# Two-layer decoder with attention, selective scans, gated FFN and mixture of experts

A Trainium2 kernel in Tile, and a series of changes to it. Each change is traced through the code, then its result is given.

The kernel keeps the activations of 1024 tokens in one SBUF tile `x` and runs two decoder layers over it. Layer 0 uses softcapped windowed attention and a feed-forward block, layer 1 uses causal attention and 32 gated experts, and both have a selective scan. TensorE projects and transposes into PSUM tiles of one bank each, VectorE and ScalarE evacuate them, GpSimd takes part of the elementwise work, and DMAs bring weights and broadcast rows. In the last phase Python generators (`states`, `moes`) interleave the trace of scan, attention and expert work. Pools with fixed slots per tag, together with the dependencies the framework records between accesses, order writes, reads and slot reuse.

## The inputs

The reference program's inputs, by name, type and shape:

~~~text
x: float32 [4, 256, 256]
ctx_1024: float32 [4, 256, 128]
L0_attn_Wq: float32 [256, 256]
L0_attn_Wk: float32 [64, 256]
L0_attn_Wv: float32 [64, 256]
L0_attn_Wo: float32 [256, 256]
L0_xattn_in_proj_w: float32 [256, 128]
L0_xattn_conv_w: float32 [256, 1, 4]
L0_xattn_conv_b: float32 [256]
L0_xattn_x_proj_w: float32 [40, 256]
L0_xattn_dt_proj_w: float32 [256, 8]
L0_xattn_dt_proj_b: float32 [256]
L0_xattn_A_log: float32 [256, 16]
L0_xattn_D: float32 [256]
L0_ffn_gate_w: float32 [704, 256]
L0_ffn_up_w: float32 [704, 256]
L0_ffn_down_w: float32 [256, 704]
L0_ffn_gate_s: float32 [704]
L0_ffn_up_s: float32 [704]
L0_ffn_down_s: float32 [256]
L1_attn_w_qkv: float32 [3072, 256]
L1_attn_w_o: float32 [256, 2048]
L1_attn_qn_g: float32 [128]
L1_attn_qn_b: float32 [128]
L1_attn_kn_g: float32 [128]
L1_attn_kn_b: float32 [128]
L1_xattn_in_proj_w: float32 [256, 128]
L1_xattn_conv_w: float32 [256, 4]
L1_xattn_conv_b: float32 [256]
L1_xattn_x_proj_w: float32 [40, 256]
L1_xattn_dt_proj_w: float32 [256, 8]
L1_xattn_dt_proj_b: float32 [256]
L1_xattn_A_log: float32 [256, 16]
L1_xattn_D: float32 [256]
L1_ffn_Wr: float32 [32, 256]
L1_ffn_br: float32 [32]
L1_ffn_W1: float32 [32, 128, 256]
L1_ffn_W2: float32 [32, 256, 128]
L1_ffn_Ws1: float32 [256, 256]
L1_ffn_Ws2: float32 [256, 256]
~~~

## The kernel

This version passes the check below. Parts that the changes do not touch are left out, as marked.

~~~python
import itertools
import math
from contextlib import ExitStack, nullcontext
import concourse.bass as bass
import concourse.tile as tile
from concourse import mybir
from concourse.masks import make_identity
from concourse._compat import with_exitstack
F32 = mybir.dt.float32
BF16 = mybir.dt.bfloat16
I32 = mybir.dt.int32
AF = mybir.ActivationFunctionType
ALU = mybir.AluOpType
AX = mybir.AxisListType
P = 128
B, S, HID = 4, 256, 256
NT = B * S // P
TOK = B * S
M_CONVW, M_CONVB, M_DTB, M_D, M_ALOG, M_COLS = 0, 8, 10, 12, 14, 46
P_GATES, P_UPS, P_COLS = 2 * M_COLS, 2 * M_COLS + 6, 2 * M_COLS + 12
R_DOWNS, R_BR, R_QG, R_QB, R_KG, R_KB, R_COLS = 0, 256, 288, 416, 544, 672, 800
C_COS0, C_SIN0, C_MASK0, C_COS1, C_SIN1, C_MASK1, C_COLS = 0, 64, 128, 512, 768, 1024, 1408
INTER = 704
NEAR = 192
NIC = 6
NH1, NKV1, D1 = 16, 4, 128
NE, EM = 32, 128
NEG = -1.0e30
SOFTCAP = 30.0
E_LOW = math.exp(-SOFTCAP)
# ... lines 31 to 58 left out
):
    nc = tc.nc
    mm = nc.tensor.matmul
    cpool = ctx.enter_context(tc.tile_pool(name="cpool", bufs=1))
    small = ctx.enter_context(tc.tile_pool(name="small", bufs=4))
    work = ctx.enter_context(tc.tile_pool(name="work", bufs=2))
    def ps(pool):
        return pool.tile([P, 512], F32, tag="ps", name="ps")
    def psum_pools(stack, **bufs):
        return [
            stack.enter_context(tc.tile_pool(name=n, bufs=k, space=bass.MemoryType.PSUM))
            for n, k in bufs.items()
        ]
    x = cpool.tile([P, NT, HID], F32, name="x")
    x_tok = x_in.rearrange("(t p) d -> p t d", p=P)
    cst1 = cpool.tile([P, C_COLS - C_COS1], F32, name="cst1")
    row = cpool.tile([P, R_COLS - R_BR], F32, name="row")
    wqkv1 = cpool.tile([P, 2, 3072], F32, name="wqkv1")
    ident = cpool.tile([P, P], F32, name="ident")
    make_identity(nc, ident)
    nhalf = cpool.tile([P, 24], F32, name="nhalf")
    nc.gpsimd.memset(nhalf, -0.5)
    dpool = ctx.enter_context(tc.tile_pool(name="dpool", bufs=1, space=bass.MemoryType.DRAM))
    for b in range(B):
        nc.sync.dma_start(out=x[:, 2 * b : 2 * b + 2, :], in_=x_tok[:, 2 * b : 2 * b + 2, :])
    def rsqrt_steps(v, n):
        r_ = small.tile([P, n], F32, tag=f"rs_r{n}", name="rs_r")
        t_ = small.tile([P, n], F32, tag=f"rs_t{n}", name="rs_t")
        nc.vector.tensor_scalar(
            r_.bitcast(I32), v.bitcast(I32), -0.5, float(0x5F3759DF), ALU.mult, ALU.add
        )
        for _ in range(3):
            nc.vector.tensor_mul(t_, r_, r_)
            nc.vector.tensor_mul(t_, t_, v)
            nc.vector.tensor_scalar(t_, t_, -0.5, 1.5, ALU.mult, ALU.add)
            nc.vector.tensor_mul(r_, r_, t_)
        return r_
    def ln_stats(srcs):
        n = len(srcs)
        mv = small.tile([P, n, 2], F32, tag="ln_mv", name="ln_mv")
        for i, s in enumerate(srcs):
            st = small.tile([P, 6], F32, tag="ln_st", name="ln_st")
            nc.vector.bn_stats(st, s)
            nc.vector.bn_aggr(mv[:, i, :], st)
        rs = small.tile([P, n], F32, tag="ln_rs", name="ln_rs")
        nb = small.tile([P, n], F32, tag="ln_nb", name="ln_nb")
# ... lines 105 to 109 left out
    def ln_transposed(b, dst, pool):
        nb, rs = ln_stats([x[:, 2 * b + c, :] for c in range(2)])
        pt = ps(pool)
        for c in range(2):
            xn = work.tile([P, HID], F32, tag="xn", name="xn")
            nc.scalar.activation(
                xn, x[:, 2 * b + c, :], AF.Identity, bias=nb[:, c : c + 1], scale=rs[:, c : c + 1]
            )
            for f in range(2):
                nc.tensor.transpose(
                    pt[:, f * 256 + c * P : f * 256 + (c + 1) * P], xn[:, f * P : (f + 1) * P], ident
                )
        nc.scalar.copy(dst, pt.rearrange("p (f t) -> p f t", f=2))
    front = ctx.enter_context(tc.tile_pool(name="front", bufs=1))
    scan = ctx.enter_context(tc.tile_pool(name="scan", bufs=3))
    y_of, loads = {}, []
    def mamba_front(l, bp, pool):
        taps, xproj, dtproj = mw[l]
        o = l * M_COLS
        u = front.tile([P, 2, 512], F32, tag="u", name="u")
        dt = front.tile([P, 2, 512], F32, tag=f"dt{bp}", name="dt")
        du = front.tile([P, 2, 512], F32, tag=f"du{bp}", name="du")
        y = front.tile([P, 2, 512], F32, tag=f"y{bp}", name="y")
        xdbl = front.tile([40, 512], F32, tag="xdbl", name="xdbl")
        negA = front.tile([P, 32], F32, tag="negA", name="negA", bufs=2)
        bc = dpool.tile([32, 512], F32, name=f"bc{l}{bp}")
# ... lines 136 to 169 left out
    def mamba_scan(parts, psd, psy=None):
        dt, du, y, negA, bc = parts
        def row_of(r, name):
            t_ = scan.tile([P, 512], F32, tag=name, name=name)
            loads.append(nc.sync.dma_start(out=t_, in_=bc[r : r + 1, :].to_broadcast([P, 512])).ins)
            return t_
        def state(n, c, bt, ct):
            a = c * 16 + n
            h = psd.tile([P, 512], F32, tag="ps", name="h")
            nc.scalar.activation(h, dt[:, c, :], AF.Exp, scale=negA[:, a : a + 1])
            db = scan.tile([P, 512], F32, tag="db", name="db")
            nc.gpsimd.tensor_mul(db, bt, du[:, c, :])
            nc.vector.tensor_tensor_scan(h, h, db, 0.0, ALU.mult, ALU.add)
            hc = scan.tile([P, 512], F32, tag="hc", name="hc")
            nc.vector.tensor_mul(hc, h, ct)
            return hc
# ... lines 186 to 192 left out
        for c in range(2):
# ... lines 194 to 201 left out
            nc.vector.tensor_add(y[:, c, :], y[:, c, :], yp)
    def run(gen, steps=99):
        for _ in range(steps):
            if next(gen, "end") == "end":
                break
    def mamba_gate(l, b, pool):
        nb, rs = ln_stats([x[:, 2 * b + c, :] for c in range(2)])
        pt = ps(pool)
        for c in range(2):
            sz = work.tile([P, S], F32, tag="sz", name="sz")
            nc.scalar.activation(
                sz, x[:, 2 * b + c, :], AF.Silu, bias=nb[:, c : c + 1], scale=rs[:, c : c + 1]
            )
            yg = work.tile([P, S], F32, tag="yg", name="yg")
            nc.vector.tensor_mul(yg, y_of[l, b // 2][:, c, (b % 2) * S : (b % 2 + 1) * S], sz)
            for lh in range(2):
                nc.tensor.transpose(
                    pt[:, lh * 256 + c * P : lh * 256 + (c + 1) * P],
                    yg[:, lh * P : (lh + 1) * P],
                    ident,
                )
        xb = x[:, 2 * b : 2 * b + 2, :]
        nc.vector.tensor_add(xb, xb, pt.rearrange("p (t d) -> p t d", t=2))
    stage_a = ctx.enter_context(ExitStack())
    mp = stage_a.enter_context(tc.tile_pool(name="mp", bufs=1))
    par = mp.tile([P, P_COLS], F32, name="par")
    ctxT = mp.tile([P, B, S + 3], F32, name="ctxT")
# ... lines 229 to 234 left out
    ):
        inproj = mp.tile([P, 256], F32, name=f"inproj{l}")
        xproj = mp.tile([P, 2, 40], F32, name=f"xproj{l}")
        dtproj = mp.tile([8, 256], F32, name=f"dtproj{l}")
        nc.scalar.dma_start(out=inproj, in_=i_)
        nc.scalar.dma_start(out=xproj, in_=x_)
        nc.scalar.dma_start(out=dtproj, in_=d_)
        mw.append([inproj, xproj, dtproj])
    ones = mp.tile([P, P], F32, name="ones")
    nc.gpsimd.memset(ones, 1.0)
    pa, pb, pc, psd, psy, pf = psum_pools(stage_a, pa=1, pb=2, pc=1, psd=2, psy=1, pf=1)
    def conv_taps(l):
        diag = mp.tile([P, 4, 2, P], F32, tag="diag", name="diag")
        taps = mp.tile([P, 4, 256], F32, name=f"taps{l}")
        w = par[:, l * M_COLS + M_CONVW : l * M_COLS + M_CONVW + 8].rearrange("p (c k) -> p k c", k=4)
        nc.vector.tensor_mul(
            diag,
            ident.unsqueeze(1).unsqueeze(1).to_broadcast([P, 4, 2, P]),
            w.unsqueeze(3).to_broadcast([P, 4, 2, P]),
        )
        for k in range(0, 4, 2):
            pw = ps(pf)
            mm(pw, lhsT=ones, rhs=diag[:, k : k + 2].rearrange("p k c e -> p (k c e)"), start=True, stop=True)
            nc.vector.tensor_mul(
                taps[:, k : k + 2, :],
                pw.rearrange("p (k e) -> p k e", k=2),
                mw[l][0].unsqueeze(1).to_broadcast([P, 2, 256]),
            )
        mw[l][0] = taps
    with ExitStack() as ph:
        wp = ph.enter_context(tc.tile_pool(name="a0w", bufs=1))
        ap = ph.enter_context(tc.tile_pool(name="a0", bufs=2))
        cst = wp.tile([P, C_COS1], F32, name="cst0")
        nc.scalar.dma_start(out=cst, in_=consts[:, 0:C_COS1])
        wqkv0 = wp.tile([P, 2, 384], F32, name="wqkv0")
        nc.sync.dma_start(out=wqkv0, in_=wqkv0_in)
        wo0 = wp.tile([P, 2, HID], F32, name="wo0")
        nc.sync.dma_start(out=wo0, in_=wo0_in)
        e_low = wp.tile([P, P], F32, name="e_low")
        nc.gpsimd.memset(e_low, E_LOW)
        far = wp.tile([P, 320], BF16, name="far")
        identb = wp.tile([P, P], BF16, name="identb")
        nc.vector.tensor_copy(identb, ident)
        for lo, hi, m in ((0, NEAR, 0), (NEAR, 320, 256)):
            src = cst[:, C_MASK0 + m : C_MASK0 + m + hi - lo]
            nc.vector.tensor_scalar(far[:, lo:hi], src, 1.0, 500.0, ALU.subtract, ALU.mult)
        prs = []
        for k in range(2):
            prs.append(wp.tile([P, 4, 384], F32, name=f"pr{k}"))
            nc.gpsimd.memset(prs[k][:, :, NEAR:256], E_LOW)
        def head0(b):
            xnT = work.tile([P, 2, S], F32, tag="xnT", name="xnT")
            ln_transposed(b, xnT, pa)
            r = ap.tile([P, 2, 12, 32], F32, tag="r", name="r")
            rr = ap.tile([P, 2, 10, 32], F32, tag="rr", name="rr")
            for c in range(2):
                pq = ps(pa)
                for f in range(2):
# ... lines 293 to 298 left out
                    )
                cos = cst[:, C_COS0 + 32 * c : C_COS0 + 32 * c + 32]
                sin = cst[:, C_SIN0 + 32 * c : C_SIN0 + 32 * c + 32]
                q3 = pq[:, 0:320].rearrange("p (h d) -> p h d", d=32)
                nc.vector.tensor_mul(r[:, c, 0:10, :], q3, cos.unsqueeze(1).to_broadcast([P, 10, 32]))
                nc.vector.tensor_mul(
                    rr[:, c].rearrange("p h (two d) -> p h two d", two=2),
                    pq[:, 0:320].rearrange("p (h two d) -> p h two d", two=2, d=16)[:, :, ::-1, :],
                    sin.rearrange("p (two d) -> p two d", two=2).unsqueeze(1).to_broadcast([P, 10, 2, 16]),
                )
                nc.scalar.copy(
                    r[:, c, 10:12, :], pq[:, 320:384].rearrange("p (h d) -> p h d", d=32)
                )
            nc.vector.tensor_add(r[:, :, 0:10, :], r[:, :, 0:10, :], rr)
            rf = r.rearrange("p c h d -> p (c h) d")
            mean = small.tile([P, 24], F32, tag="a0_mean", name="a0_mean")
            nc.vector.tensor_reduce(mean, rf, AX.X, ALU.add)
            nc.vector.scalar_tensor_tensor(
                rf, mean.unsqueeze(2).to_broadcast([P, 24, 32]), -1.0 / 32, rf, ALU.mult, ALU.add
            )
            sq = ap.tile([P, 24, 32], F32, tag="sq", name="sq")
            nc.scalar.activation(sq, rf, AF.Square)
            rs = small.tile([P, 2, 12], F32, tag="a0_rs", name="a0_rs")
            rs24 = rs.rearrange("p c h -> p (c h)")
            nc.vector.tensor_reduce(rs24, sq, AX.X, ALU.add)
            nc.vector.tensor_scalar(rs24, rs24, 1.0 / 32, 1e-6, ALU.mult, ALU.add)
            rs = rsqrt_steps(rs24, 24).rearrange("p (c h) -> p c h", c=2)
            qn = ap.tile([P, 2, 8, 32], F32, tag="qn", name="qn")
            krep = ap.tile([P, 2, 2, 4, 32], F32, tag="krep", name="krep")
            vn = ap.tile([P, 2, 2, 33], F32, tag="vn", name="vn")
            nc.gpsimd.memset(vn[:, :, :, 32:33], 1.0)
            nc.vector.tensor_mul(
                qn, r[:, :, 0:8, :], rs[:, :, 0:8].unsqueeze(3).to_broadcast([P, 2, 8, 32])
            )
            nc.vector.tensor_mul(
                vn[:, :, :, 0:32], r[:, :, 10:12, :], rs[:, :, 10:12].unsqueeze(3).to_broadcast([P, 2, 2, 32])
            )
            for c in range(2):
                nc.gpsimd.tensor_mul(
                    krep[:, c],
                    r[:, c, 8:10, :].unsqueeze(2).to_broadcast([P, 2, 4, 32]),
                    rs[:, c, 8:10].unsqueeze(2).unsqueeze(3).to_broadcast([P, 2, 4, 32]),
                )
            return qn, krep, vn
        def tail0(b, qn, krep, vn):
            qkT = ap.tile([P, 4, S], F32, tag="qkT", name="qkT")
# ... lines 345 to 360 left out
            at = ap.tile([P, 2, 8, 32], F32, tag="at", name="at")
            for g in range(2):
# ... lines 363 to 388 left out
                mm(
                    po4[:, 0],
                    lhsT=e_low,
                    rhs=vn[:, 1, g, :].unsqueeze(1).to_broadcast([P, 4, 33]),
                    start=True,
                    stop=False,
# ... lines 395 to 400 left out
                rden = small.tile([P, 2, 4], F32, tag="rden", name="rden")
# ... lines 402 to 407 left out
            attnT = ap.tile([P, 2, S], F32, tag="attnT", name="attnT")
# ... lines 409 to 447 left out
    wmean = cpool.tile([P, 2, 20], F32, name="wmean")
# ... lines 449 to 452 left out
    with ExitStack() as ph:
        wp = ph.enter_context(tc.tile_pool(name="f0w", bufs=1))
        fp = ph.enter_context(tc.tile_pool(name="f0", bufs=2))
        downs = wp.tile([P, HID], F32, name="downs")
        nc.sync.dma_start(out=downs, in_=rows[:, R_DOWNS : R_DOWNS + HID].to_broadcast([P, HID]))
        gw = wp.tile([P, 2, INTER], F32, name="gw")
        nc.sync.dma_start(out=gw, in_=gate_in)
        uw = wp.tile([P, 2, INTER], F32, name="uw")
        nc.sync.dma_start(out=uw, in_=up_in)
        dw = wp.tile([P, NIC, HID], F32, name="dw")
# ... lines 463 to 466 left out
        for hf in range(2):
            if hf == 1:
                run(s01)
            xnT = wp.tile([P, 2, 512], F32, tag="f_xnT", name="f_xnT")
# ... lines 471 to 473 left out
            hT = wp.tile([P, NIC, 512], F32, tag="hT", name="hT")
            for ic in range(NIC):
# ... lines 476 to 486 left out
                sg = fp.tile([P, 512], F32, tag="sg", name="sg")
# ... lines 488 to 514 left out
    with ExitStack() as ph:
        wp = ph.enter_context(tc.tile_pool(name="a1w", bufs=1))
        ap = ph.enter_context(tc.tile_pool(name="a1", bufs=2))
        ps_q, ps_s, ps_t, ps_o, psd = psum_pools(ph, ps_q=2, ps_s=1, ps_t=2, ps_o=1, psd1=2)
        scans = [mamba_scan(p, psd) for p in scans]
        wo1 = wp.tile([P, NH1, HID], F32, name="wo1")
        nc.sync.dma_start(out=wo1, in_=wo1_in)
        tabs = []
        for gcol, bcol in ((R_QG, R_QB), (R_KG, R_KB)):
            g_ = row[:, gcol - R_BR : gcol - R_BR + D1]
            b_ = row[:, bcol - R_BR : bcol - R_BR + D1]
            cg = wp.tile([P, 2, D1], F32, name=f"cg{gcol}")
            sg = wp.tile([P, 2, D1], F32, name=f"sg{gcol}")
            bt = wp.tile([P, 2, D1], F32, name=f"bt{gcol}")
            bs = wp.tile([P, 2, D1], F32, name=f"bs{gcol}")
# ... lines 530 to 544 left out
        btT = wp.tile([P, S], F32, name="btT")
        ptb = ps(ps_t)
        for c in range(2):
            nc.tensor.transpose(ptb[:, c * P : (c + 1) * P], tabs[0][2][:, c, :], ident)
        nc.vector.tensor_scalar(btT, ptb[:, 0:S], qks, None, ALU.mult)
        def rsqrt(ss, scale):
            v = small.tile([P, 2, 4], F32, tag="rq", name="rq")
            nc.vector.tensor_scalar(v, ss, 1.0 / D1 / scale**2, 1e-5 / scale**2, ALU.mult, ALU.add)
            nc.gpsimd.tensor_tensor(v, v, nhalf[:, 0:8].rearrange("p (c h) -> p c h", c=2), ALU.pow)
            return v
        def project(xnT, c, ch):
            pq = ps(ps_q)
            for f in range(2):
                mm(
                    pq,
                    lhsT=xnT[:, f, c * P : (c + 1) * P],
                    rhs=wqkv1[:, f, ch * 512 : (ch + 1) * 512],
                    start=(f == 0),
                    stop=(f == 1),
                )
            return pq
        def rotate(xnT, c, ch, ss):
            cg, sg, _ = tabs[ch == 4]
            pq = project(xnT, c, ch)
            for i in range(4):
                sq = ap.tile([P, D1], F32, tag="sq", name="sq", bufs=2)
# ... lines 571 to 573 left out
            qr = ap.tile([P, 4, D1], F32, tag="qr", name="qr", bufs=2)
            qs = ap.tile([P, 4, D1], F32, tag="qs", name="qs", bufs=1)
            nc.vector.tensor_mul(
                qs.rearrange("p h (two d) -> p h two d", two=2),
                pq.rearrange("p (h two d) -> p h two d", h=4, two=2)[:, :, ::-1, :],
                sg[:, c, :].rearrange("p (two d) -> p two d", two=2).unsqueeze(1).to_broadcast([P, 4, 2, 64]),
            )
            p4 = pq.rearrange("p (h d) -> p h d", h=4)
            nc.vector.tensor_mul(p4, p4, cg[:, c, :].unsqueeze(1).to_broadcast([P, 4, D1]))
            nc.vector.tensor_add(qr, p4, qs)
            return qr
        def transposed(qr, c, dst):
            pt = ps(ps_t)
            for i in range(4):
                nc.tensor.transpose(pt[:, i * P : (i + 1) * P], qr[:, i, :], ident)
            nc.scalar.copy(dst[:, :, c * P : (c + 1) * P], pt.rearrange("p (h t) -> p h t", h=4))
        def queries(xnT, g, qT):
            ss = small.tile([P, 2, 4], F32, tag="qss", name="qss")
            for c in range(2):
                transposed(rotate(xnT, c, g, ss[:, c, :]), c, qT)
            return rsqrt(ss, qks)
        def keys_values(b):
            xnT = work.tile([P, 2, S], F32, tag="xnT", name="xnT")
            ln_transposed(b, xnT, ps_t)
            kT = ap.tile([P, NKV1, S], F32, tag="kT", name="kT")
            ss = small.tile([P, 2, 4], F32, tag="qss", name="qss")
            krs = [rotate(xnT, c, 4, ss[:, c, :]) for c in range(2)]
            rk = rsqrt(ss, 1.0)
            for c in range(2):
                for i in range(4):
                    nc.vector.scalar_tensor_tensor(
                        krs[c][:, i, :], krs[c][:, i, :], rk[:, c, i : i + 1], tabs[1][2][:, c, :],
                        ALU.mult, ALU.add,
                    )
                transposed(krs[c], c, kT)
            return xnT, kT
        def offsets(kT):
            e = ap.tile([P, NKV1, 384], F32, tag="e", name="e", bufs=1)
            pe = ps(ps_s)
            mm(pe, lhsT=btT[:, 0:P], rhs=kT[:, :, 0:P], start=True, stop=True)
            nc.vector.tensor_add(
                e[:, :, 0:P],
                pe.rearrange("p (g k) -> p g k", g=4),
                mask1[:, 0:P].unsqueeze(1).to_broadcast([P, 4, P]),
            )
            for gp in range(2):
                pe = ps(ps_s)
                mm(pe, lhsT=btT[:, P:256], rhs=kT[:, 2 * gp : 2 * gp + 2, :], start=True, stop=True)
                nc.vector.tensor_add(
                    e[:, 2 * gp : 2 * gp + 2, P:384],
                    pe.rearrange("p (g k) -> p g k", g=2),
                    mask1[:, P:384].unsqueeze(1).to_broadcast([P, 2, 256]),
                )
            return e
        def values(xnT):
            vt = ap.tile([P, 2, NKV1 * D1], F32, tag="vt", name="vt", bufs=1)
            for c in range(2):
                nc.scalar.copy(vt[:, c, :], project(xnT, c, 5))
            return vt
        spare = [ps_s]
        def next_spare():
            spare.append(spare.pop(0))
            return spare[-1]
        def scores(qT, rq, kT, e):
            sc = ap.tile([P, 4, 384], F32, tag="sc", name="sc")
            p0 = ps(next_spare())
            for j in range(4):
                mm(p0[:, j * P : (j + 1) * P], lhsT=qT[:, j, 0:P], rhs=kT[:, 0:P], start=True, stop=True)
            for j in range(4):
                nc.vector.scalar_tensor_tensor(
                    sc[:, j, 0:P], p0[:, j * P : (j + 1) * P], rq[:, 0, j : j + 1], e[:, 0:P],
                    ALU.mult, ALU.add,
                )
            for jp in range(2):
                p1 = ps(next_spare())
                for j in range(2):
                    mm(
                        p1[:, j * 256 : (j + 1) * 256],
                        lhsT=qT[:, 2 * jp + j, P:256],
                        rhs=kT,
                        start=True,
                        stop=True,
                    )
                for j in range(2):
                    h = 2 * jp + j
                    nc.vector.scalar_tensor_tensor(
                        sc[:, h, P:384], p1[:, j * 256 : (j + 1) * 256], rq[:, 1, h : h + 1], e[:, P:384],
                        ALU.mult, ALU.add,
                    )
            nm = small.tile([P, 2, 4], F32, tag="nm", name="nm")
            nc.vector.tensor_reduce(nm[:, 0, :], sc[:, :, 0:P], AX.X, ALU.max, negate=True)
            nc.vector.tensor_reduce(nm[:, 1, :], sc[:, :, P:384], AX.X, ALU.max, negate=True)
            rsum = small.tile([P, 2, 4], F32, tag="rsum", name="rsum")
            for j in range(4):
                for qc, part in ((0, sc[:, j, 0:P]), (1, sc[:, j, P:384])):
                    nc.scalar.activation(
                        part, part, AF.Exp, bias=nm[:, qc, j : j + 1], accum_out=rsum[:, qc, j : j + 1]
                    )
            pace.append(nc.vector.reciprocal(rsum, rsum).ins)
            for qc, part, w in ((0, sc[:, :, 0:P], P), (1, sc[:, :, P:384], 256)):
                nc.gpsimd.tensor_mul(part, part, rsum[:, qc, :].unsqueeze(2).to_broadcast([P, 4, w]))
            return sc
        def weighted(sc, vt, g, oT):
            vcols = slice(g * D1, (g + 1) * D1)
            pTb = ap.tile([P, 4, P], F32, tag="pTb", name="pTb", bufs=1)
# ... lines 679 to 682 left out
            for jp in range(2):
                pTa = ap.tile([P, 2, 2, P], F32, tag="pTa", name="pTa")
# ... lines 685 to 701 left out
                nc.scalar.copy(oT[:, 2 * jp : 2 * jp + 2, :], po.rearrange("p (j q) -> p j q", j=2))
        def project_out(b, gp, oTs):
            pout = ps(ps_o)
            for c in range(2):
                for h in range(8):
                    mm(
                        pout[:, c * 256 : (c + 1) * 256],
                        lhsT=oTs[h // 4][:, h % 4, c * P : (c + 1) * P],
                        rhs=wo1[:, 8 * gp + h, :],
                        start=(h == 0),
                        stop=(h == 7),
# ... lines 713 to 715 left out
        gp = ph.enter_context(tc.tile_pool(name="gates", bufs=1))
        def route(xnT, pool):
            nt = NT // 2
            room = front.tile([P, 512], F32, tag="xdbl", name="room")
            cut = itertools.accumulate((64, 128, 96, 96, 48, 48, 32))
            wr, sig, hi, lo, gsel, gm, top = [room[:, e - n : e] for e, n in zip(cut, (64, 128, 96, 96, 48, 48, 32))]
            wr = wr.rearrange("p (f e) -> p f e", f=2)
# ... lines 723 to 729 left out
            gate = gp.tile([P, nt, NE], F32, tag="gate", name="gate", bufs=2)
            pr = ps(pool)
            for t in range(nt):
                for f in range(2):
                    mm(
                        pr[:, t * NE : (t + 1) * NE],
                        lhsT=xnT[:, f, t * P : (t + 1) * P],
                        rhs=wr[:, f, :],
# ... lines 738 to 740 left out
            nc.vector.tensor_add(
                sig,
                pr[:, 0 : nt * NE].rearrange("p (t e) -> p t e", t=nt),
                row[:, 0:NE].unsqueeze(1).to_broadcast([P, nt, NE]),
            )
            nc.scalar.activation(sig, sig, AF.Sigmoid)
            yield None
            s4 = sig.rearrange("p t (g k) -> p (t g) k", k=4)
            pair = [s4[:, :, k] for k in range(4)]
            for k in range(2):
                nc.vector.tensor_tensor(hi[:, k, :], pair[2 * k], pair[2 * k + 1], ALU.max)
                nc.vector.tensor_tensor(lo[:, k, :], pair[2 * k], pair[2 * k + 1], ALU.min)
            nc.vector.tensor_tensor(hi[:, 2, :], hi[:, 0, :], hi[:, 1, :], ALU.max)
            nc.vector.tensor_tensor(lo[:, 2, :], hi[:, 0, :], hi[:, 1, :], ALU.min)
            nc.vector.tensor_tensor(lo[:, 0, :], lo[:, 0, :], lo[:, 1, :], ALU.max)
            nc.vector.tensor_tensor(lo[:, 2, :], lo[:, 2, :], lo[:, 0, :], ALU.max)
            nc.vector.memset(gsel, 8.0)
            nc.vector.tensor_add(
                gsel[:, :, 0:8],
                hi[:, 2, :].rearrange("p (t g) -> p t g", t=nt),
                lo[:, 2, :].rearrange("p (t g) -> p t g", t=nt),
            )
            yield None
            esel = gp.tile([P, nt, NE + 2], F32, tag="esel", name="esel")
            nc.vector.memset(esel, 8.0)
            for t in range(nt):
                nc.vector.max(top[:, t, :], gsel[:, t, :])
                nc.vector.match_replace(gm[:, t, :], top[:, t, :], gsel[:, t, :], -8.0)
            nc.vector.tensor_scalar(gm, gm, -8.0, None, ALU.is_equal)
            for t in range(nt):
                nc.vector.tensor_mul(
                    esel[:, t, 0:NE].rearrange("p (g k) -> p g k", k=4),
                    sig[:, t, :].rearrange("p (g k) -> p g k", k=4),
                    gm[:, t, 0:8].unsqueeze(2).to_broadcast([P, 8, 4]),
                )
            em = gp.tile([P, nt, NE + 2], F32, tag="em", name="em")
            for t in range(nt):
                nc.vector.max(top[:, t, :], esel[:, t, :])
                nc.vector.match_replace(em[:, t, :], top[:, t, :], esel[:, t, :], -8.0)
            nc.vector.scalar_tensor_tensor(
                gate, em[:, :, 0:NE], -8.0, sig, ALU.is_equal, ALU.mult
            )
            yield None
            gs = gp.tile([P, nt], F32, tag="gs", name="gs")
            nc.vector.tensor_reduce(gs, gate, AX.X, ALU.add)
            nc.vector.tensor_scalar(gs, gs, 1e-20, None, ALU.add)
            nc.vector.reciprocal(gs, gs)
            nc.vector.tensor_mul(gate, gate, gs.unsqueeze(2).to_broadcast([P, nt, NE]))
            nc.vector.tensor_scalar(gate, gate, 2.5, None, ALU.mult)
            return gate
        slots = ["u", "du0", "y0"]
        def moe(hf, ps_p, ps_h, acc):
            xnT = front.tile([P, 2, 512], F32, tag=f"dt{hf}", name="moe_xnT")
            for bb in range(2):
                ln_transposed(2 * hf + bb, xnT[:, :, bb * S : (bb + 1) * S], ps_p)
            gate = yield from route(xnT, ps_p)
            gt = dpool.tile([NE, 512], F32, name=f"gt{hf}")
            gpos = gp.tile([P, 4 * NE], F32, tag="gpos", name="gpos")
            nc.vector.tensor_scalar(gpos, gate.rearrange("p t e -> p (t e)"), 1e-30, None, ALU.max)
            root = rsqrt_steps(gpos, 4 * NE)
            done = nc.vector.tensor_mul(root, root, gate.rearrange("p t e -> p (t e)")).ins
            pg = ps(ps_p)
            for t in range(4):
                mm(pg[0:NE, t * P : (t + 1) * P], lhsT=root[:, t * NE : (t + 1) * NE], rhs=ident, start=True, stop=True)
            gT = gp.tile([P, 512], F32, tag="hT", name="gT", bufs=4)[0:NE, :]
            nc.scalar.copy(gT, pg[0:NE, :])
            nc.sync.dma_start(out=gt, in_=gT)
            yield done
            def weights(src1, src2):
                slots.append(slots.pop(0))
                w = front.tile([P, 2, 512], F32, tag=slots[-1], name="w")
                nc.sync.dma_start(out=w[:, :, 0:256].rearrange("p e (f m) -> p e f m", f=2), in_=src1)
                nc.sync.dma_start(out=w[:, :, 256:512], in_=src2)
                return w
            def rows(e):
                g = gp.tile([P, 512], F32, tag="gr", name="gr", bufs=2)
                nc.sync.dma_start(out=g, in_=gt[e : e + 1, :].to_broadcast([P, 512]))
                return g
            gated = []
            def hidden(w, g=None):
                ph_ = ps(ps_h)
                for f in range(2):
                    mm(ph_, lhsT=w[:, f * P : (f + 1) * P], rhs=xnT[:, f, :], start=(f == 0), stop=(f == 1))
                h = gp.tile([P, 512], F32, tag="hT", name="hT", bufs=4)
                if g is None:
                    nc.scalar.activation(h, ph_, AF.Relu)
                else:
                    gated.append(nc.vector.scalar_tensor_tensor(h, ph_, 0.0, g, ALU.max, ALU.mult).ins)
                nc.scalar.activation(h, h, AF.Square)
                return h
            po = [ps(p) for p in acc]
            def add_out(w, h, start=False, stop=False):
                for t in range(4):
                    mm(
                        po[t // 2][:, (t % 2) * 256 : (t % 2 + 1) * 256],
                        lhsT=h[:, t * P : (t + 1) * P],
                        rhs=w[:, 256:512],
                        start=start and t % 2 == 0,
                        stop=stop and t % 2 == 1,
                    )
            ws = weights(ws1_in, ws2_in)
            waiting = [(ws[:, j, :], hidden(ws[:, j, :])) for j in range(2)]
            done = 0
            for ep in range(NE // 2):
                w = weights(w1_in[:, 2 * ep : 2 * ep + 2], w2_in[:, 2 * ep : 2 * ep + 2])
                for i in range(2):
                    waiting.append((w[:, i, :], hidden(w[:, i, :], rows(2 * ep + i))))
                    add_out(*waiting.pop(0), start=(done == 0))
                    done += 1
                yield gated[-1]
            add_out(*waiting.pop(0))
            add_out(*waiting.pop(0), stop=True)
            for t2 in range(2):
                xb = x[:, 4 * hf + 2 * t2 : 4 * hf + 2 * t2 + 2, :]
# ... lines 855 to 858 left out
        def finish():
            b, g, sc, xnT = scored.pop(0)
            if g == 0:
                vts[:] = [values(xnT)]
            vt = vts[0]
            oTs.append(ap.tile([P, 4, S], F32, tag="oT", name="oT", bufs=2))
            weighted(sc, vt, g, oTs[-1])
            if g % 2 == 1:
                project_out(b, g // 2, oTs)
                oTs.clear()
        def score():
            b, g, qT, rq, kT, xnT = queued.pop(0)
            if g == 0:
                es[:] = [offsets(kT)]
            e = es[0]
            scored.append((b, g, scores(qT, rq, kT[:, g, :], e[:, g, :]), xnT))
        EARLY = 19
        moes = [moe(0, ps_t, ps_t, [ps_q, ps_q]), moe(1, psd, psd, [ps_s, ps_o])]
        states = itertools.chain(*scans)
        ready = None
        for b in range(B):
            xnT, kT = keys_values(b)
            for g in range(NKV1):
                qT = ap.tile([P, 4, S], F32, tag="qT", name="qT", bufs=2)
                rq = queries(xnT, g, qT)
                queued.append((b, g, qT, rq, kT, xnT))
                if len(queued) > 1:
                    score()
                if len(scored) > 1:
                    finish()
                step = 4 * b + g
                with tc.issue_after(pace[-3]) if len(pace) > 2 else nullcontext():
                    if step < 13:
                        run(states, EARLY * (step + 1) // 13 - EARLY * step // 13)
                if step == 12:
                    for bb in range(2):
                        mamba_gate(1, bb, ps_t)
                    spare[:] = [psd, ps_s, psd]
                if step > 12:
                    next(moes[0])
        score()
        ready = next(moes[0])
        while scored:
            finish()
        left = 32 - EARLY
        for i in range(12):
            with tc.issue_after(ready):
                run(states, left * (i + 1) // 12 - left * i // 12)
            ready = next(moes[0])
        run(states)
        for bb in range(2, 4):
            mamba_gate(1, bb, psd)
        for _ in range(4):
            next(moes[1])
            next(moes[0])
        run(moes[0])
        run(moes[1])
def _constants():
    import numpy as np
    f32 = np.float32
    c = np.zeros((P, C_COLS), f32)
    pos = np.arange(S, dtype=f32)
    for dim, c_cos, c_sin in ((32, C_COS0, C_SIN0), (D1, C_COS1, C_SIN1)):
        inv = f32(1.0) / f32(1000000.0) ** (np.arange(0, dim, 2, dtype=f32) / f32(dim))
        fr = (pos[:, None] * inv[None, :].astype(f32)).astype(f32)
        cos, sin = np.cos(fr), np.sin(fr)
        cos = np.concatenate([cos, cos], 1).reshape(2, P, dim).transpose(1, 0, 2).reshape(P, 2 * dim)
        sin = np.concatenate([-sin, sin], 1).reshape(2, P, dim).transpose(1, 0, 2).reshape(P, 2 * dim)
        c[:, c_cos : c_cos + 2 * dim] = cos
        c[:, c_sin : c_sin + 2 * dim] = sin
    i = np.arange(256)[None, :]
    j = np.arange(P)[:, None]
    win = np.where((j <= i) & (j > i - 64), 1.0, -1.0)
    c[:, C_MASK0 : C_MASK0 + 256] = win
    c[:, C_MASK0 + 256 : C_MASK0 + 384] = win[:, 0:P]
    causal = np.where(np.arange(P)[None, :] > np.arange(P)[:, None], NEG, 0.0)
    c[:, C_MASK1 : C_MASK1 + P] = causal
    c[:, C_MASK1 + 256 : C_MASK1 + 384] = causal
    return c
def kernel(**inputs):
    import numpy as np
    import concourse.bacc as bacc
    from concourse.bass_utils import run_bass_kernel_spmd
    a = {k: np.asarray(v) for k, v in inputs.items()}
    f32 = np.float32
    def chunks(w):
        k, n = w.shape
        return w.reshape(k // P, P, n).transpose(1, 0, 2)
    def percol(v):
        return chunks(v.reshape(v.shape[0], -1)).reshape(P, -1)
    def pad768(v):
        o = np.zeros((NIC * P,) + v.shape[1:], f32)
        o[: v.shape[0]] = v
        return o
    cols = []
    for l in range(2):
# ... lines 955 to 971 left out
    arrays = {
        "x": a["x"].reshape(TOK, HID),
        "ctxT": a["ctx_1024"].reshape(TOK, P).T,
        "params": np.concatenate(cols, 1),
        "rows": np.concatenate(rows)[None, :],
        "consts": _constants(),
        "wqkv0": chunks(
# ... lines 979 to 983 left out
        "m0_dtproj": a["L0_xattn_dt_proj_w"].T,
        "gate": chunks(a["L0_ffn_gate_w"].T),
        "up": chunks(a["L0_ffn_up_w"].T),
        "down": chunks(pad768(a["L0_ffn_down_w"].T)),
# ... lines 988 to 992 left out
        "wr": chunks(a["L1_ffn_Wr"].T),
        "w1": a["L1_ffn_W1"].reshape(NE, EM, 2, P).transpose(3, 0, 2, 1),
        "w2": a["L1_ffn_W2"].transpose(2, 0, 1),
        "ws1": a["L1_ffn_Ws1"].reshape(2, EM, 2, P).transpose(3, 0, 2, 1),
# ... lines 997 to 1000 left out
    args = [
        nc.dram_tensor(n, v.shape, mybir.dt.from_np(v.dtype), kind="ExternalInput").ap()
        for n, v in arrays.items()
    ]
    args.append(nc.dram_tensor("out_dram", (TOK, HID), F32, kind="ExternalOutput").ap())
# ... lines 1006 to 1010 left out
~~~

## The check

Each version is built for the chip and then run in the instruction-level simulator with its race detector on. The run must end, and the outputs must be finite and agree with the reference within bounds. A version can fail by a data race (a PSUM bank conflict among them), a semaphore race, a deadlock, NaN or inf, wrong values, a read of memory that it has not written, or a refusal by the build. The simulator fills memory that was never written with NaN and refuses most reads of bytes that still belong to an earlier tile. Tile gives a tile its slot at its first write; tiles of one tag take their slots in the order in which the code first writes them, while other ready work may be reordered; a deadlock over slots is found when the kernel is built.

## Change 1, to the kernel above

~~~diff
--- before.py
+++ after.py
@@ -645,7 +645,7 @@
                     ALU.mult, ALU.add,
                 )
             for jp in range(2):
-                p1 = ps(next_spare())
+                p1 = ps(ps_s)
                 for j in range(2):
                     mm(
                         p1[:, j * 256 : (j + 1) * 256],
~~~

In `scores`, both `p1` tiles are now always taken from `ps_s`, while `p0` still takes its pool from `next_spare()`. Two things are to be checked: whether the single slot of `ps_s` is released by the reads of each tile before the next `p1` is first written, and whether `p0` tiles drawn from `psd` and the `h` tiles of `mamba_scan` can share its two slots without a deadlock.

`ps_s` has one slot. Each `p1` gets two `mm` writes of 256 columns and then two `scalar_tensor_tensor` reads with `rq[:, 1, h : h + 1]` and `e[:, P:384]`; no later line of `scores` touches it. Those reads need only operands written earlier, so the first `mm` of `jp` = 1 waits for two reads that wait for nothing behind them. In `offsets` each `pe` is read by one `tensor_add` ahead of the next. `moes[1]` takes `ps_s` for `po` only once it is advanced past its `yield done`, behind every `score()`. The slot is released each time.

`spare[:] = [psd, ps_s, psd]` is set at the end of step 12. Four `scores` calls follow, with `p0` from `psd`, `ps_s`, `psd`, `psd`. No `run(states, ...)` stands between them, because `step < 13` bars it until the loop over `left`.

An `h` has three accessors, all inside `state`, which returns only `hc`. A `p0` has four writes and four reads, all ahead of the next tile. With two slots, each first write waits only for reads earlier in the code, and `tc.issue_after(pace[-3])` also points backwards, so no circle closes.

Verdict: it passes the check.

Result: the version passed the check.

## Change 2, on top of change 1

~~~diff
--- before.py
+++ after.py
@@ -630,13 +630,9 @@
             for c in range(2):
                 nc.scalar.copy(vt[:, c, :], project(xnT, c, 5))
             return vt
-        spare = [ps_s]
-        def next_spare():
-            spare.append(spare.pop(0))
-            return spare[-1]
         def scores(qT, rq, kT, e):
             sc = ap.tile([P, 4, 384], F32, tag="sc", name="sc")
-            p0 = ps(next_spare())
+            p0 = ps(ps_s)
             for j in range(4):
                 mm(p0[:, j * P : (j + 1) * P], lhsT=qT[:, j, 0:P], rhs=kT[:, 0:P], start=True, stop=True)
             for j in range(4):
@@ -744,7 +740,6 @@
                 row[:, 0:NE].unsqueeze(1).to_broadcast([P, nt, NE]),
             )
             nc.scalar.activation(sig, sig, AF.Sigmoid)
-            yield None
             s4 = sig.rearrange("p t (g k) -> p (t g) k", k=4)
             pair = [s4[:, :, k] for k in range(4)]
             for k in range(2):
@@ -760,7 +755,6 @@
                 hi[:, 2, :].rearrange("p (t g) -> p t g", t=nt),
                 lo[:, 2, :].rearrange("p (t g) -> p t g", t=nt),
             )
-            yield None
             esel = gp.tile([P, nt, NE + 2], F32, tag="esel", name="esel")
             nc.vector.memset(esel, 8.0)
             for t in range(nt):
@@ -780,7 +774,6 @@
             nc.vector.scalar_tensor_tensor(
                 gate, em[:, :, 0:NE], -8.0, sig, ALU.is_equal, ALU.mult
             )
-            yield None
             gs = gp.tile([P, nt], F32, tag="gs", name="gs")
             nc.vector.tensor_reduce(gs, gate, AX.X, ALU.add)
             nc.vector.tensor_scalar(gs, gs, 1e-20, None, ALU.add)
@@ -805,7 +798,7 @@
             gT = gp.tile([P, 512], F32, tag="hT", name="gT", bufs=4)[0:NE, :]
             nc.scalar.copy(gT, pg[0:NE, :])
             nc.sync.dma_start(out=gt, in_=gT)
-            yield done
+            yield
             def weights(src1, src2):
                 slots.append(slots.pop(0))
                 w = front.tile([P, 2, 512], F32, tag=slots[-1], name="w")
@@ -813,10 +806,9 @@
                 nc.sync.dma_start(out=w[:, :, 256:512], in_=src2)
                 return w
             def rows(e):
-                g = gp.tile([P, 512], F32, tag="gr", name="gr", bufs=2)
+                g = gp.tile([P, 512], F32, tag="gr", name="gr", bufs=3)
                 nc.sync.dma_start(out=g, in_=gt[e : e + 1, :].to_broadcast([P, 512]))
                 return g
-            gated = []
             def hidden(w, g=None):
                 ph_ = ps(ps_h)
                 for f in range(2):
@@ -825,7 +817,7 @@
                 if g is None:
                     nc.scalar.activation(h, ph_, AF.Relu)
                 else:
-                    gated.append(nc.vector.scalar_tensor_tensor(h, ph_, 0.0, g, ALU.max, ALU.mult).ins)
+                    nc.vector.scalar_tensor_tensor(h, ph_, 0.0, g, ALU.max, ALU.mult)
                 nc.scalar.activation(h, h, AF.Square)
                 return h
             po = [ps(p) for p in acc]
@@ -847,7 +839,7 @@
                     waiting.append((w[:, i, :], hidden(w[:, i, :], rows(2 * ep + i))))
                     add_out(*waiting.pop(0), start=(done == 0))
                     done += 1
-                yield gated[-1]
+                yield
             add_out(*waiting.pop(0))
             add_out(*waiting.pop(0), stop=True)
             for t2 in range(2):
@@ -872,10 +864,8 @@
                 es[:] = [offsets(kT)]
             e = es[0]
             scored.append((b, g, scores(qT, rq, kT[:, g, :], e[:, g, :]), xnT))
-        EARLY = 19
+        LAST0 = 13
         moes = [moe(0, ps_t, ps_t, [ps_q, ps_q]), moe(1, psd, psd, [ps_s, ps_o])]
-        states = itertools.chain(*scans)
-        ready = None
         for b in range(B):
             xnT, kT = keys_values(b)
             for g in range(NKV1):
@@ -888,29 +878,23 @@
                     finish()
                 step = 4 * b + g
                 with tc.issue_after(pace[-3]) if len(pace) > 2 else nullcontext():
-                    if step < 13:
-                        run(states, EARLY * (step + 1) // 13 - EARLY * step // 13)
-                if step == 12:
+                    if step < LAST0:
+                        run(scans[0], 16 * (step + 1) // LAST0 - 16 * step // LAST0)
+                    else:
+                        run(scans[1], 1)
+                if step == LAST0:
                     for bb in range(2):
                         mamba_gate(1, bb, ps_t)
-                    spare[:] = [psd, ps_s, psd]
-                if step > 12:
-                    next(moes[0])
+                    run(moes[0], 1)
         score()
-        ready = next(moes[0])
         while scored:
             finish()
-        left = 32 - EARLY
-        for i in range(12):
-            with tc.issue_after(ready):
-                run(states, left * (i + 1) // 12 - left * i // 12)
-            ready = next(moes[0])
-        run(states)
+        for _ in range(14):
+            run(moes[0], 1)
+            run(scans[1], 1)
         for bb in range(2, 4):
             mamba_gate(1, bb, psd)
-        for _ in range(4):
-            next(moes[1])
-            next(moes[0])
+        run(moes[1], 1)
         run(moes[0])
         run(moes[1])
 def _constants():
~~~

The scan and expert schedules are rearranged around `LAST0`, `next_spare` and the yields in `route` are removed, and `gr` gets three buffers. Two things are to be checked: whether `gate = yield from route(xnT, ps_p)` binds `gate` to the tile that `route` returns, and whether every addition into `y` by `scans[0]` is issued before `mamba_gate` reads it.

With its three `yield None` lines deleted, `route` is an ordinary function: the call runs the body and returns the tile `gate`, shaped `[P, nt, NE]`. `yield from` in `moe` then iterates over that tile. Indexing is NumPy-like along a leading axis of 128, so each `next` hands out one row, `gate[0]`, `gate[1]` and onward, and the name is bound no earlier than after 128 rows. With `steps=99`, `moes[0]` is advanced 1 + 14 + 99 = 114 times and `moes[1]` 1 + 99 = 100 times. Both remain inside that line, in front of `gpos`, `po` and the closing `for t2 in range(2)` loop.

The quotas for `scans[0]` sum to 16 over steps 0 to 12, half of the 32 steps that `left = 32 - EARLY` counted for two scans. `mamba_gate` stands at step 13, behind those calls, and is not what decides.

Every token's output needs the expert sum in `po`, and for neither `hf` is that sum ever issued. No finished value goes to `out_dram`, so it keeps the NaN with which the simulator fills unwritten memory, in every element.

Verdict: it produces NaN or inf.

Result: the version produced NaN or inf.

~~~text
output 0 (4, 256, 256): relative error nan (under 2e-2 is asked for); farthest at (0, 0, 0): nan for -2.0897014141082764; 262144 of 262144 elements are not finite
~~~

## Change 3, on top of change 1

~~~diff
--- before.py
+++ after.py
@@ -630,13 +630,9 @@
             for c in range(2):
                 nc.scalar.copy(vt[:, c, :], project(xnT, c, 5))
             return vt
-        spare = [ps_s]
-        def next_spare():
-            spare.append(spare.pop(0))
-            return spare[-1]
         def scores(qT, rq, kT, e):
             sc = ap.tile([P, 4, 384], F32, tag="sc", name="sc")
-            p0 = ps(next_spare())
+            p0 = ps(ps_s)
             for j in range(4):
                 mm(p0[:, j * P : (j + 1) * P], lhsT=qT[:, j, 0:P], rhs=kT[:, 0:P], start=True, stop=True)
             for j in range(4):
@@ -744,7 +740,6 @@
                 row[:, 0:NE].unsqueeze(1).to_broadcast([P, nt, NE]),
             )
             nc.scalar.activation(sig, sig, AF.Sigmoid)
-            yield None
             s4 = sig.rearrange("p t (g k) -> p (t g) k", k=4)
             pair = [s4[:, :, k] for k in range(4)]
             for k in range(2):
@@ -760,7 +755,6 @@
                 hi[:, 2, :].rearrange("p (t g) -> p t g", t=nt),
                 lo[:, 2, :].rearrange("p (t g) -> p t g", t=nt),
             )
-            yield None
             esel = gp.tile([P, nt, NE + 2], F32, tag="esel", name="esel")
             nc.vector.memset(esel, 8.0)
             for t in range(nt):
@@ -780,7 +774,6 @@
             nc.vector.scalar_tensor_tensor(
                 gate, em[:, :, 0:NE], -8.0, sig, ALU.is_equal, ALU.mult
             )
-            yield None
             gs = gp.tile([P, nt], F32, tag="gs", name="gs")
             nc.vector.tensor_reduce(gs, gate, AX.X, ALU.add)
             nc.vector.tensor_scalar(gs, gs, 1e-20, None, ALU.add)
@@ -793,19 +786,17 @@
             xnT = front.tile([P, 2, 512], F32, tag=f"dt{hf}", name="moe_xnT")
             for bb in range(2):
                 ln_transposed(2 * hf + bb, xnT[:, :, bb * S : (bb + 1) * S], ps_p)
-            gate = yield from route(xnT, ps_p)
+            gate = route(xnT, ps_p)
             gt = dpool.tile([NE, 512], F32, name=f"gt{hf}")
-            gpos = gp.tile([P, 4 * NE], F32, tag="gpos", name="gpos")
-            nc.vector.tensor_scalar(gpos, gate.rearrange("p t e -> p (t e)"), 1e-30, None, ALU.max)
-            root = rsqrt_steps(gpos, 4 * NE)
-            done = nc.vector.tensor_mul(root, root, gate.rearrange("p t e -> p (t e)")).ins
+            root = rsqrt_steps(gate.rearrange("p t e -> p (t e)"), 4 * NE)
+            nc.vector.tensor_mul(root, root, gate.rearrange("p t e -> p (t e)"))
             pg = ps(ps_p)
             for t in range(4):
                 mm(pg[0:NE, t * P : (t + 1) * P], lhsT=root[:, t * NE : (t + 1) * NE], rhs=ident, start=True, stop=True)
             gT = gp.tile([P, 512], F32, tag="hT", name="gT", bufs=4)[0:NE, :]
             nc.scalar.copy(gT, pg[0:NE, :])
             nc.sync.dma_start(out=gt, in_=gT)
-            yield done
+            yield
             def weights(src1, src2):
                 slots.append(slots.pop(0))
                 w = front.tile([P, 2, 512], F32, tag=slots[-1], name="w")
@@ -816,7 +807,6 @@
                 g = gp.tile([P, 512], F32, tag="gr", name="gr", bufs=2)
                 nc.sync.dma_start(out=g, in_=gt[e : e + 1, :].to_broadcast([P, 512]))
                 return g
-            gated = []
             def hidden(w, g=None):
                 ph_ = ps(ps_h)
                 for f in range(2):
@@ -825,7 +815,7 @@
                 if g is None:
                     nc.scalar.activation(h, ph_, AF.Relu)
                 else:
-                    gated.append(nc.vector.scalar_tensor_tensor(h, ph_, 0.0, g, ALU.max, ALU.mult).ins)
+                    nc.vector.scalar_tensor_tensor(h, ph_, 0.0, g, ALU.max, ALU.mult)
                 nc.scalar.activation(h, h, AF.Square)
                 return h
             po = [ps(p) for p in acc]
@@ -847,7 +837,7 @@
                     waiting.append((w[:, i, :], hidden(w[:, i, :], rows(2 * ep + i))))
                     add_out(*waiting.pop(0), start=(done == 0))
                     done += 1
-                yield gated[-1]
+                yield
             add_out(*waiting.pop(0))
             add_out(*waiting.pop(0), stop=True)
             for t2 in range(2):
@@ -872,10 +862,8 @@
                 es[:] = [offsets(kT)]
             e = es[0]
             scored.append((b, g, scores(qT, rq, kT[:, g, :], e[:, g, :]), xnT))
-        EARLY = 19
+        LAST0 = 13
         moes = [moe(0, ps_t, ps_t, [ps_q, ps_q]), moe(1, psd, psd, [ps_s, ps_o])]
-        states = itertools.chain(*scans)
-        ready = None
         for b in range(B):
             xnT, kT = keys_values(b)
             for g in range(NKV1):
@@ -888,29 +876,23 @@
                     finish()
                 step = 4 * b + g
                 with tc.issue_after(pace[-3]) if len(pace) > 2 else nullcontext():
-                    if step < 13:
-                        run(states, EARLY * (step + 1) // 13 - EARLY * step // 13)
-                if step == 12:
+                    if step < LAST0:
+                        run(scans[0], 16 * (step + 1) // LAST0 - 16 * step // LAST0)
+                    else:
+                        run(scans[1], 1)
+                if step == LAST0:
                     for bb in range(2):
                         mamba_gate(1, bb, ps_t)
-                    spare[:] = [psd, ps_s, psd]
-                if step > 12:
-                    next(moes[0])
+                    run(moes[0], 1)
         score()
-        ready = next(moes[0])
         while scored:
             finish()
-        left = 32 - EARLY
-        for i in range(12):
-            with tc.issue_after(ready):
-                run(states, left * (i + 1) // 12 - left * i // 12)
-            ready = next(moes[0])
-        run(states)
+        for _ in range(14):
+            run(moes[0], 1)
+            run(scans[1], 1)
         for bb in range(2, 4):
             mamba_gate(1, bb, psd)
-        for _ in range(4):
-            next(moes[1])
-            next(moes[0])
+        run(moes[1], 1)
         run(moes[0])
         run(moes[1])
 def _constants():
~~~

The scan and expert schedules are rearranged around `LAST0`, `route` becomes a plain call, and `rsqrt_steps` takes `gate` directly in place of `gpos`. Two things are to be checked: whether every addition into `y` by `scans[0]` is issued before `mamba_gate` reads it, and whether `root` is finite for every value that `gate` can hold, zero included.

The quotas `16 * (step + 1) // LAST0 - 16 * step // LAST0` sum to 16 over steps 0 to 12. The version it starts from counts 32 steps for both scans in `left = 32 - EARLY`, which is 16 each. `mamba_gate(1, bb, ps_t)` stands at step 13, behind those sixteen calls. What decides is the other place.

In `route`, `esel` ends in two pads of 8.0, so the eight largest entries of a token are the pads and six experts. `ALU.is_equal` against -8.0 leaves the other 26 of 32 gates at exactly 0.0, and the later multiplications keep them there. `rsqrt_steps` now receives these zeros as `v`.

For `v` = 0 the integer line gives 0x5F3759DF rounded to fp32, and these bits read as about 1.32e19. In the first trip `t_` is 1.75e38, then 0, then 1.5, and `r_` becomes 1.98e19. In the second trip `nc.vector.tensor_mul(t_, r_, r_)` gives 3.93e38, above the fp32 maximum of 3.40e38, so `t_` is infinite for every zero gate. The next product, infinity times 0, is NaN. A chip would be harmed too, since the `mm` with `ident` spreads a NaN over the expert's row.

Verdict: it produces NaN or inf.

Result: the version produced NaN or inf.

~~~text
NonfiniteError: rs_t_4845 has 13312 nonfinite elements, 81.25%
~~~

## Change 4, to the kernel above

~~~diff
--- before.py
+++ after.py
@@ -309,7 +309,6 @@
                 nc.scalar.copy(
                     r[:, c, 10:12, :], pq[:, 320:384].rearrange("p (h d) -> p h d", d=32)
                 )
-            nc.vector.tensor_add(r[:, :, 0:10, :], r[:, :, 0:10, :], rr)
             rf = r.rearrange("p c h d -> p (c h) d")
             mean = small.tile([P, 24], F32, tag="a0_mean", name="a0_mean")
             nc.vector.tensor_reduce(mean, rf, AX.X, ALU.add)
~~~

In `head0`, the `nc.vector.tensor_add` that adds `rr` into `r[:, :, 0:10, :]` after the loop over `c` is removed. Two things are to be checked: whether `r[:, :, 0:10, :]` holds both the cosine and the sine term of the rotation when `mean` is reduced, and whether the slots of `rr` are released correctly for later calls given its remaining accesses.

Inside the loop over `c`, `r[:, c, 0:10, :]` has one write, `q3` times `cos`. The sine product goes to another tile, `rr[:, c]`, and `nc.scalar.copy` fills heads 10 and 11 of `r`. After the loop come `rf = r.rearrange("p c h d -> p (c h) d")` and `nc.vector.tensor_reduce(mean, rf, AX.X, ALU.add)`, and no line between the loop and the reduction joins the two tiles. The ten rotated heads therefore hold the cosine term alone.

At position 0 the sine is 0 and the values are right. At position 1 the first frequency is 1, so an element keeps 0.540 of itself and loses 0.841 of its partner. Removing a mean and scaling a whole head cannot bring the partner back. `qn` takes heads 0 to 7 and `krep` heads 8 and 9, so the layer 0 scores come from vectors that are not rotated, and the outputs are wrong.

`rr` has two slots in `ap`. Its remaining accessors are the two VectorE writes for `c` = 0 and 1, its release depends on exactly these, and a later `rr` waits only for them. The slots stay in order; the fault is one of values.

Verdict: it gives wrong values.

Result: the version gave wrong values.

~~~text
output 0 (4, 256, 256): relative error 5.550e-02 (under 2e-2 is asked for); farthest at (3, 8, 8): 17.601680755615234 for 19.567188262939453
~~~

## Change 5, to the kernel above

~~~diff
--- before.py
+++ after.py
@@ -300,7 +300,6 @@
                 cos = cst[:, C_COS0 + 32 * c : C_COS0 + 32 * c + 32]
                 sin = cst[:, C_SIN0 + 32 * c : C_SIN0 + 32 * c + 32]
                 q3 = pq[:, 0:320].rearrange("p (h d) -> p h d", d=32)
-                nc.vector.tensor_mul(r[:, c, 0:10, :], q3, cos.unsqueeze(1).to_broadcast([P, 10, 32]))
                 nc.vector.tensor_mul(
                     rr[:, c].rearrange("p h (two d) -> p h two d", two=2),
                     pq[:, 0:320].rearrange("p (h two d) -> p h two d", two=2, d=16)[:, :, ::-1, :],
~~~

In `head0`, the `nc.vector.tensor_mul` that writes `q3` times `cos` into `r[:, c, 0:10, :]` is removed. Two things are to be checked: whether `r` still takes its slot in order through its remaining first write, the `nc.scalar.copy` into `r[:, c, 10:12, :]`, and whether `r[:, :, 0:10, :]` has been written with the cosine term before the `tensor_add` with `rr` reads it.

`r` is a tile of tag `r` in `ap`, which has two slots, and a tile takes its slot at its first write. With the cosine line gone, that write is `nc.scalar.copy` into `r[:, c, 10:12, :]` for `c` = 0. It needs only the `pq` matmuls, and each call of `head0` makes it once per `c`, so the `r` tiles still take slots in call order. `rr` has its own tag and is written by VectorE as before. Slots are not the problem.

Per partition `r` holds 2 × 12 × 32 = 768 values. The two copies write heads 10 and 11 of each `c`, which is 2 × 64 = 128 values. The other 640, `r[:, :, 0:10, :]`, have no writer left between the tile's allocation and the end of the loop; `q3` is still formed, but only as a view.

The next line, `nc.vector.tensor_add(r[:, :, 0:10, :], r[:, :, 0:10, :], rr)`, takes those 640 values as its first input. Already in the first call this reads SBUF bytes that nothing has written. A chip would add stale bytes in place of the cosine term, so it would be harmed as well.

Verdict: it reads memory that it has not written, or goes out of bounds.

Result: the version read memory that it had not written, or went out of bounds.

~~~text
RuntimeError: Attempt to read data for sbuf tensor r_221 (id: 45) accessed memory that's uninitialized
~~~
